# A change to a kernel

A Trainium2 kernel in raw Bass for eight cores. Each change is traced through the code before it is run; then its result is given, and at the end why.

## The inputs

The reference program's inputs, by name, type and shape, before any split over the cores:

~~~text
L0_attn_a_x: float32 [8, 2048, 1024]
L0_attn_a_Wq: float32 [1024, 1024]
L0_attn_a_Wk: float32 [1024, 1024]
L0_attn_a_Wv: float32 [1024, 1024]
L0_attn_b_norm1_w: float32 [1024]
L0_attn_b_Wq: float32 [1024, 1024]
L0_attn_b_Wk: float32 [1024, 1024]
L0_attn_b_Wv: float32 [1024, 1024]
L0_attn_b_beta_w: float32 [1024, 1]
L0_attn_b_beta_b: float32 [1]
L0_attn_b_Wo: float32 [1024, 1024]
L0_attn_b_alpha_logit: float32 [1024]
L0_attn_b_norm2_w: float32 [1024]
L0_attn_b_w_gate: float32 [1024, 2048]
L0_attn_b_w_up: float32 [1024, 2048]
L0_attn_b_w_down: float32 [2048, 1024]
L0_ffn_w_router: float32 [1024]
L0_ffn_W1: float32 [1024, 4096]
L0_ffn_b1: float32 [4096]
L0_ffn_W2: float32 [4096, 1024]
L0_ffn_b2: float32 [1024]
~~~

## The kernel

This version passes the check below. Parts that the changes do not touch are left out, as marked.

~~~python
import numpy as np
import ml_dtypes
from contextlib import ExitStack
import concourse.bass as bass
import concourse.mybir as mybir
from concourse.bass_utils import run_bass_kernel_spmd
F32 = mybir.dt.float32
BF16 = mybir.dt.bfloat16
I32 = mybir.dt.int32
AF = mybir.ActivationFunctionType
ALU = mybir.AluOpType
AX = mybir.AxisListType.X
BF = ml_dtypes.bfloat16
P = 128
B = 8
T = 2048
D = 1024
HID = 2048
FF = 4096
GAMMA = 0.96875
C2 = 256
NT = T // P
# ... lines 23 to 29 stand in the diff
HT = T // 2
def build_consts():
    c = {}
    c['ident16'] = np.eye(P, dtype=np.float32).astype(BF)
    c['ident32'] = np.eye(P, dtype=np.float32)
    c['ones32'] = np.ones((P, P), dtype=np.float32)
    jj = np.arange(P)[:, None]
    ii = np.arange(P)[None, :]
    c['mask_jle'] = (jj <= ii).astype(np.float32).astype(BF)
    c['mask_gt'] = (jj > ii).astype(np.float32).astype(BF)
    c['mask_jlt'] = (jj < ii).astype(np.float32).astype(BF)
    c['ones16'] = np.ones((P, 1), dtype=np.float32).astype(BF)
    tok = np.arange(P)[:, None] + P * np.arange(NT)[None, :]
    c['nlater'] = (T - 1 - tok).astype(np.float32)
    c['tokbig'] = (2 * T + tok).astype(np.float32)
    c['lane16'] = np.tile(np.arange(P, dtype=np.float32), (P, 1)).astype(BF)
    perm = np.zeros((P, 32), dtype=np.float32)
    perm[:, 0:8] = np.arange(8)
    perm[:, 8:15] = P * np.arange(1, 8)
    perm[:, 15:31] = P * np.arange(NT)
    perm[:, 31] = np.arange(P)
    c['perm'] = perm
# ... lines 52 to 58 stand in the diff
    [('ab_m_lst', 3)],
    [('a_wv1', 16), ('ab_xrl1', 64), ('ab_m_xadd', 64)],
    [('a_wq', 16), ('ab_vecs', 80), ('ab_wg0', 16)],
    [('a_wk', 16), ('ab_wv_ld', 16), ('ab_wu0', 16)],
# ... lines 63 to 71 left out
    [('a_ld2', 128), ('ab_bmm', 1), ('ab_m_gmm', 64)],
    [('a_ld3', 128), ('ab_bbv', 1), ('ab_m_umm', 64)],
    [('a_ld4', 128), ('ab_beta', 1), ('ab_m_pev', 64)],
    [('a_ld5', 128), ('ab_vmm', 32)],
# ... lines 76 to 83 stand in the diff
    [('a_qev', 16), ('ab_wos', 1)],
    [('a_stat', 32), ('ab_pmm', 64)],
    [('a_coef', 32), ('ab_pev', 64)],
    [('a_diag', 32), ('ab_invT', 4)],
    [('a_ymm', 32), ('ab_invTe', 4)],
    [('a_ysum', 16), ('ab_invA', 24)],
    [('a_ytr', 16), ('ab_invAe', 24)],
    [('a_yev', 16), ('ab_invC', 24)],
# ... lines 92 to 99 left out
    [('a_xlast', 32)],
# ... lines 101 to 197 left out
class Mem:
# ... lines 199 to 201 left out
    def sb(self, name, shape, dtype):
        return self.es.enter_context(self.nc.sbuf_tensor(name, list(shape), dtype))
    def ps(self, name, shape, dtype=F32):
        return self.es.enter_context(self.nc.psum_tensor(name, list(shape), dtype))
def build_nc():
# ... lines 207 to 212 stand in the diff
    cD = {}
    for nm, arr in consts.items():
        dt = BF16 if arr.dtype == BF else F32
        cD[nm] = nc.dram_tensor('c_' + nm, list(arr.shape), dt, kind='ExternalInput').ap()
    out = nc.dram_tensor('out', [T, D], F32, kind='ExternalOutput').ap()
    sel_dram = nc.dram_tensor('sel_dram', [T, SELW // 2], F32)
    y_dram = nc.dram_tensor('y_dram', [T, D], F32)
    upd_dram = nc.dram_tensor('upd_dram', [T // 2 + 1, D], F32)
    cD['zrow'] = nc.dram_tensor('c_zrow', [1, D], F32, kind='ExternalInput').ap()
# ... lines 222 to 230 stand in the diff
    for line in SIGNALS:
        h = b.es.enter_context(nc.semaphore(line[0][0]))
        base = 0
        for name, count in line:
            handles[name], bases[name], totals[name] = (h, base, count)
            base += count
    def sem(name):
        return handles[name]
    def at(name, count):
        return bases[name] + count
# ... lines 241 to 245 left out
    x_tok = b.sb('x_tok', (P, NT * D), F32)
    cS = {}
    for nm, arr in consts.items():
        dt = BF16 if arr.dtype == BF else F32
        cS[nm] = b.sb('cs_' + nm, arr.shape, dt)
# ... lines 251 to 258 left out
    idx_sel = b.sb('idx_sel', (P, 8), I32)
    w_sel = b.sb('w_sel', (P, 8), F32)
    fb1_s = b.sb('fb1_s', (P, FF // P), F32)
    mv = b.sb('a_mv', (P, 2 * B * NT), F32)
# ... lines 263 to 270 stand in the diff
    bn12 = mv[:, 0:12 * NT]
    ab_v8, ab_rec8, ab_sq8 = (dotw[:, k * 2 * NT:(k + 1) * 2 * NT] for k in range(3))
    m_rec, m_score, m_dot, m_a1, m_a2, m_red, m_nb, m_cum = (coef[:, k * NT:(k + 1) * NT] for k in range(8))
    arena = (nc.sbuf_base + 31) // 32 * 32
    def at_kib(name, shape, dtype, kib):
        return nc.alloc_sbuf_tensor_at(name, list(shape), dtype, offset=arena + int(kib * 1024))
# ... lines 277 to 294 left out
        at_.update(onehot=at_['sdg'], rowv=at_['sdg'] + 4, prm=at_['sdg'] + 5)
    MOD_SHAPE.update(onehot=((P, NT * P), BF16), rowv=((P, 16 * NT), BF16), prm=((P, 18 * NT), F32))
# ... lines 297 to 302 left out
    def stage_psum(name):
        es_ps = ExitStack()
        pa = [es_ps.enter_context(nc.psum_tensor(f'{name}_a{i}', [P, 512], F32)) for i in range(6)]
        pr = es_ps.enter_context(nc.psum_tensor(f'{name}_r', [P, 1024], F32))
        es_ps.close()
# ... lines 308 to 311 left out
    def center_router(v, r_bc):
        v.tensor_reduce(out=m_red[:, 0:1], in_=r_bc[:, :], axis=AX, op=ALU.add)
# ... lines 314 to 318 left out
    def router_dot_tile(v, inv, tt, i):
        ii = v.scalar_tensor_tensor(out=dot_scrs[inv][i % 2], in0=x_tok[:, tt * D:(tt + 1) * D], scalar=1.0, in1=r_bcs[inv][:, :],
# ... lines 321 to 324 left out
    def emit_attn_a():
# ... lines 326 to 329 left out
        x_last = at_kib('x_last', (P, 2 * D), F32, 48)
        ring = at_kib('ring', (P, 2 * NSLOT * D), F32, 48)
        wvd = at_kib('wvd', (P, D), F32, 32)
        s_fm = at_kib('s_fm', (P, 2 * T), F32, 32)
        decay = at_kib('decay', (P, T), F32, 100)
        wvs_bc = at_kib('wvs_bc', (P, D), F32, 112)
        ownln = at_kib('ownln', (P, D), BF16, 116)
# ... lines 337 to 350 stand in the diff
        mps = [es_ps.enter_context(nc.psum_tensor(f'mps{i}', [P, T], F32)) for i in range(2)]
        es_ps.close()
        y_fm3 = y_fm[:, :].rearrange('p (dt t) -> p dt t', dt=ND)
        def x_tile(n):
            slot = n % (2 * NSLOT)
            return ring[:, slot * D:(slot + 1) * D]
        def unit_of(n):
# ... lines 358 to 374 stand in the diff
            def load_unit(u):
                k = u % NSLOT
                s.dma_start(out=ring[:, 2 * k * D:2 * (k + 1) * D].rearrange('p (q d) -> p q d', q=2),
                            in_=x_all[2 * u:2 * u + 2, :, :].rearrange('q p d -> p q d')).then_inc(sem(f'a_ld{k}'), 16)
            load_unit(0)
            for h in range(4):
                s.dma_start(out=wv32[:, 2 * h * D:2 * (h + 1) * D].rearrange('p (k n) -> p k n', k=2),
                            in_=wD['aWv'].rearrange('(k p) n -> p k n', p=P)[:, 2 * h:2 * h + 2, :]).then_inc(sem(f'a_wv{h}'), 16)
            for u in range(1, NUNIT):
                if u >= NSLOT:
                    old = u - NSLOT
# ... lines 386 to 398 stand in the diff
            g.reg_mov(bc2_reg, T - 1)
            g.reg_mov(bcz_reg, T // 2)
            for nm in consts:
                g.dma_start(out=cS[nm][:, :], in_=cD[nm]).then_inc(sem('ld_c'), 16)
            g.wait_ge(sem('a_wvmm'), at('a_wvmm', 1))
            g.dma_start(out=wq16[:, :].rearrange('p (k n) -> p k n', k=ND),
                        in_=wD['aWq'].rearrange('(k p) n -> p k n', p=P)).then_inc(sem('a_wq'), 16)
            g.memset(half4[:, :], 0.5)
            g.drain()
            for gi in range(NGRP):
                tt = gi // 2
# ... lines 410 to 428 stand in the diff
                                in_=wD['aWk'].rearrange('(k p) n -> p k n', p=P)).then_inc(sem('a_wk'), 16)
            g.wait_ge(sem('a_ytr'), at('a_ytr', NT))
            g.dma_start(out=r_bcs[0][:, :], in_=wD['f_router'][0, :].partition_broadcast(P)).then_inc(sem('v0_ldr'), 16)
            g.dma_start(out=b2_bcs[0][:, :], in_=wD['fb2'][0, :].partition_broadcast(P)).then_inc(sem('v0_ldb2'), 16)
            g.dma_start(out=fb1_s[:, :], in_=wD['fb1']).then_inc(sem('ld_fb1'), 16)
            def state_product(c, side):
                tt = c + side * (NT // 2)
                sc = s_fm[:, (c % 2) * T:(c % 2 + 1) * T]
                g.tensor_tensor(out=x_tok[:, tt * D:(tt + 1) * D], in0=x_tok[:, tt * D:(tt + 1) * D],
                                in1=sc[:, side::2], op=ALU.mult).then_inc(sem('a_prod'), 1)
            def add_x(i):
                c, side = divmod(i, 2)
                tt = c + side * (NT // 2)
# ... lines 442 to 448 stand in the diff
                for side in range(2):
                    if c + side >= 2:
                        g.wait_ge(sem('a_dots'), at('a_dots', 2 * (c - 1) + side))
                    state_product(c, side)
                    add_x(2 * c + side)
# ... lines 454 to 456 left out
            g.dma_start(out=mod_buf[0]['w1'][:, :].rearrange('p (k n) -> p k n', k=ND),
                        in_=wD['fW1'].rearrange('(k p) n -> p k n', p=P)[:, :, 0:D]).then_inc(sem('v0_ldw1'), 16)
        @blk.scalar
        def attn_a_scalar(s):
            def stats(gi, between=None):
                js = [j for j in range(4) if j not in bn_tiles(gi)]
                s.drain()
                for q, j in enumerate(js):
                    n = tile_of(gi, j)
                    u = unit_of(n)
                    s.wait_ge(sem(f'a_ld{u % NSLOT}'), at(f'a_ld{u % NSLOT}', 16 * (u // NSLOT + 1)))
                    s.activation(out=scr_s[:, q * D:(q + 1) * D], in_=x_tile(n), func=AF.Identity, scale=-1.0 / D,
                                 accum_out=mv[:, 2 * n:2 * n + 1])
# ... lines 470 to 472 left out
                for q, j in enumerate(js):
                    n = tile_of(gi, j)
                    ii = s.activation(out=scr_s[:, q * D:(q + 1) * D], in_=x_tile(n), func=AF.Square,
                                      bias=mv[:, 2 * n:2 * n + 1], accum_out=mv[:, 2 * n + 1:2 * n + 2])
                ii.then_inc(sem('a_stat'), 1)
            def q_evict(tt):
                s.wait_ge(sem('a_qmm'), at('a_qmm', tt + 1))
                s.activation(out=x_tok[:, tt * D:(tt + 1) * D], in_=qps[:, :], func=AF.Identity, scale=32.0).then_inc(sem('a_qev'), 1)
# ... lines 481 to 485 left out
            for i in (*range(NT - 3), NT - 2, NT - 3, NT - 1):
                c, side = divmod(i, 2)
                tt = c + side * (NT // 2)
# ... lines 489 to 494 left out
                s.activation(out=scr_s[:, 0:D], in_=x_tok[:, tt * D:(tt + 1) * D], func=AF.Identity, scale=1.0 / (32.0 * D),
                             accum_out=ag2[:, 2 * tt:2 * tt + 1])
                s.drain()
                s.activation(out=scr_s[:, D:2 * D], in_=x_tok[:, tt * D:(tt + 1) * D], func=AF.Square, scale=-1.0 / 32.0,
                             bias=ag2[:, 2 * tt:2 * tt + 1], accum_out=ag2[:, 2 * tt + 1:2 * tt + 2]).then_inc(sem('a_tstat'), 1)
        @blk.tensor
        def attn_a_tensor(t):
            t.wait_ge(sem('ld_c'), at('ld_c', total('ld_c')))
            t.wait_ge(sem('a_wvdiag'), at('a_wvdiag', 1))
            for dt in range(ND):
                ii = t.matmul(qps[:, dt * P:(dt + 1) * P], lhsT=cS['ones32'][:, :], rhs=wvd[:, dt * P:(dt + 1) * P],
                              start=True, stop=True)
# ... lines 507 to 530 stand in the diff
                if tt == 0:
                    t.wait_ge(sem('a_wq'), at('a_wq', 16))
                    t.wait_ge(sem('a_coef'), at('a_coef', 1))
                else:
                    t.wait_ge(sem('a_qev'), at('a_qev', tt))
                t.wait_ge(sem('a_ownev'), at('a_ownev', tt + 1))
                for h in range(2):
                    for dt in range(ND):
                        ii = t.matmul(qps[:, h * 512:(h + 1) * 512], lhsT=ownfm[:, dt * P:(dt + 1) * P],
                                      rhs=wq16[:, dt * D + h * 512:dt * D + (h + 1) * 512],
                                      start=(dt == 0), stop=(dt == ND - 1))
# ... lines 542 to 561 stand in the diff
                        ii = t.matmul(mps[c % 2][:, nq * 512:(nq + 1) * 512], lhsT=wk16[:, dt * D + c * P:dt * D + (c + 1) * P],
                                      rhs=y_fm[:, dt * T + nq * 512:dt * T + (nq + 1) * 512],
                                      start=(dt == 0), stop=(dt == ND - 1))
                return ii
            own_project(NT - 1)
            y_transpose(NT - 1)
            t.wait_ge(sem('a_wk'), at('a_wk', 16))
            t.wait_ge(sem('a_yev'), at('a_yev', NT - 1))
            k_products(0, (0, 1)).then_inc(sem('a_mmm'), 1)
            k_products(0, (2,))
            t.wait_ge(sem('a_yev'), at('a_yev', NT))
            k_products(0, (3,)).then_inc(sem('a_mmm'), 1)
            t.wait_ge(sem('a_qev'), at('a_qev', NT))
# ... lines 575 to 580 left out
        def attn_a_vector(v):
            for dt in range(ND):
                if dt % 2 == 0:
                    v.wait_ge(sem(f'a_wv{dt // 2}'), at(f'a_wv{dt // 2}', 16))
                v.tensor_reduce(out=wvs_col[:, dt:dt + 1], in_=wv32[:, dt * D:(dt + 1) * D], axis=AX, op=ALU.add)
            def dots(gi, js):
                for j in js:
                    n = tile_of(gi, j)
                    u = unit_of(n)
                    v.wait_ge(sem(f'a_ld{u % NSLOT}'), at(f'a_ld{u % NSLOT}', 16 * (u // NSLOT + 1)))
                    v.scalar_tensor_tensor(out=scr_v[:, j % 2 * D:(j % 2 + 1) * D], in0=x_tile(n), scalar=1.0, in1=wvs_bc[:, :],
                                           op0=ALU.mult, op1=ALU.mult, accum_out=dotw[:, n:n + 1])
                    if j in bn_tiles(gi):
                        v.bn_stats(sbn[:, 12 * j:12 * j + 6], x_tile(n)[:, 0:512])
                        v.bn_stats(sbn[:, 12 * j + 6:12 * j + 12], x_tile(n)[:, 512:1024])
                v.drain()
            def bn_finish(gi):
                js = bn_tiles(gi)
                for j in js:
                    n = tile_of(gi, j)
                    v.bn_aggr(mv[:, 2 * n:2 * n + 2], sbn[:, 12 * j:12 * j + 12])
                v.drain()
                n0 = tile_of(gi, js[0])
                v.tensor_tensor(out=mv[:, 2 * n0:2 * n0 + 2 * len(js)], in0=mv[:, 2 * n0:2 * n0 + 2 * len(js)],
                                in1=cS['bn_scale'][:, 0:2 * len(js)], op=ALU.mult)
                v.drain()
            def coefs(gi):
                c0 = 4 * gi
                v.wait_ge(sem('a_stat'), at('a_stat', gi + 1))
                v.tensor_scalar(out=inv4[:, 0:4], in0=mv[:, 2 * c0 + 1:2 * c0 + 8:2], scalar1=D * 1e-05, scalar2=None, op0=ALU.add)
                v.drain()
                v.reciprocal(out=inv8[:, c0:c0 + 4], in_=inv4[:, 0:4])
# ... lines 613 to 639 stand in the diff
                else:
                    v.tensor_copy(y_fm3[:, :, tt * P:(tt + 1) * P], try3).then_inc(sem('a_yev'), 1)
            v.wait_ge(sem('ld_c'), at('ld_c', total('ld_c')))
            v.drain()
            for dt in range(ND):
                ii = v.tensor_scalar(out=wvd[:, dt * P:(dt + 1) * P], in0=cS['ident32'][:, :], scalar1=wvs_col[:, dt:dt + 1],
# ... lines 646 to 648 left out
            v.tensor_reduce(out=wvs_mean, in_=qps[:, :], axis=AX, op=ALU.add)
# ... lines 650 to 652 left out
            v.tensor_scalar(out=wvs_bc[:, :], in0=qps[:, :], scalar1=wvs_mean, scalar2=float(D), op0=ALU.add, op1=ALU.mult)
            v.drain()
            for tt in range(NT):
                dots(2 * tt, (0, 1))
# ... lines 657 to 672 stand in the diff
            own_evict(NT - 1)
            y_finish(NT - 1)
            y_evict(NT - 1)
            v.memset(decay[:, 0:2], 0.0)
            v.memset(decay[:, 2:HT + 2], GAMMA)
            v.drain()
            def router_dot(i):
                c, side = divmod(i, 2)
                tt = c + side * (NT // 2)
# ... lines 682 to 700 left out
            v.wait_ge(sem('a_xlast'), at('a_xlast', 32))
            for side in range(2):
                tt = ND - 1 + side * (NT // 2)
                v.tensor_tensor(out=x_tok[:, tt * D:(tt + 1) * D], in0=x_tok[:, tt * D:(tt + 1) * D],
                                in1=s_fm[:, T + side:2 * T:2], op=ALU.mult)
                v.drain()
                v.tensor_tensor(out=x_tok[:, tt * D:(tt + 1) * D], in0=x_tok[:, tt * D:(tt + 1) * D],
                                in1=x_last[:, side * D:(side + 1) * D], op=ALU.add).then_inc(sem('a_xsum'), 1)
# ... lines 709 to 713 left out
    def xn_block(s, tb):
# ... lines 715 to 720 left out
        for tt in range(4 * tb, 4 * tb + 4):
            s.activation(out=rows[:, tt % 4 * SELW:tt % 4 * SELW + D], in_=x_tok[:, tt * D:(tt + 1) * D], func=AF.Identity,
                         scale=st['rstd'][:, tt:tt + 1], bias=st['nmr'][:, tt:tt + 1]).then_inc(sem('v1_xn'), 1)
    def bn_tile_hook(v, tt):
        v.drain()
        v.bn_stats(bn12[:, 12 * tt:12 * tt + 6], x_tok[:, tt * D:tt * D + 512])
        v.bn_stats(bn12[:, 12 * tt + 6:12 * tt + 12], x_tok[:, tt * D + 512:(tt + 1) * D])
    bstat = inv8
# ... lines 729 to 751 left out
    def norm_stats(v, tt):
        v.wait_ge(sem(xin(tt)), at(xin(tt), total(xin(tt))))
        v.bn_stats(bn12[:, 12 * tt:12 * tt + 6], x_tok[:, tt * D:tt * D + 512])
        v.bn_stats(bn12[:, 12 * tt + 6:12 * tt + 12], x_tok[:, tt * D + 512:(tt + 1) * D])
    def norm_group_roots(v, g):
        lo, hi = NORM_GROUPS[g]
        n = hi - lo
        v.drain()
        for tt in range(lo, hi):
# ... lines 761 to 768 left out
        lo, hi = NORM_GROUPS[g]
# ... lines 770 to 772 left out
        lo, hi = NORM_GROUPS[g]
# ... lines 774 to 783 left out
    htr = [es_htr.enter_context(nc.psum_tensor(f'ab_ht{i}', [P, D], BF16)) for i in range(2)]
# ... lines 785 to 793 left out
    def h_evict(v, tt):
        v.wait_ge(sem('ab_htr'), at('ab_htr', tt + 1))
        sb, tl = divmod(tt, 4)
        v.tensor_tensor(out=h_fm[:, sb * 4096:(sb + 1) * 4096].rearrange('p (dt t) -> p dt t', dt=ND)[:, :, tl * P:(tl + 1) * P],
                        in0=htr[tt % 2][:, :].rearrange('p (dt t) -> p dt t', dt=ND),
                        in1=n1w.unsqueeze(2).to_broadcast([P, ND, P]), op=ALU.mult).then_inc(sem('ab_hev'), 1)
    def emit_mod(inv):
# ... lines 801 to 815 left out
        selv = sel_dram.ap()
# ... lines 817 to 824 left out
        es_ps = ExitStack()
        bc = es_ps.enter_context(nc.psum_tensor(V + 'bc', [P, T], F32))
        rk = es_ps.enter_context(nc.psum_tensor(V + 'rk', [P, 512], F32))
        selps = [es_ps.enter_context(nc.psum_tensor(V + f'selps{i}', [P, D], BF16)) for i in range(2)]
        pos = es_ps.enter_context(nc.psum_tensor(V + 'pos', [P, 512], F32))
        es_ps.close()
        es_ps = ExitStack()
        h1ps = [es_ps.enter_context(nc.psum_tensor(V + f'h1ps{i}', [P, 512], F32)) for i in range(4)]
        h2ps = [es_ps.enter_context(nc.psum_tensor(V + f'h2ps{i}', [P, 512], F32)) for i in range(4)]
        es_ps.close()
        @blk.gpsimd
        def mod_gpsimd(g):
# ... lines 837 to 839 left out
            for c in range(8):
                g.indirect_dma_start(out=sel32[:, c * SELW // 2:(c + 1) * SELW // 2], out_offset=None, in_=selv,
                                     in_offset=bass.IndirectOffsetOnAxis(idx_sel[:, c:c + 1], axis=0), bounds_check=bc2_reg,
                                     oob_is_err=True).then_inc(sem(V + f'gat{c}'), 16)
            g.dma_start(out=w2[:, :].rearrange('p (k n) -> p k n', k=ND),
                        in_=wD['fW2'].rearrange('(k p) n -> p k n', p=P)[:, 0:ND, :]).then_inc(sem(V + 'ldw2'), 16)
            for q in range(1, NQ4):
                g.wait_ge(sem(V + 'h1mm'), at(V + 'h1mm', up0[q]))
                g.dma_start(out=w1[:, :].rearrange('p (k n) -> p k n', k=ND),
                            in_=wD['fW1'].rearrange('(k p) n -> p k n', p=P)[:, :, q * D:(q + 1) * D]).then_inc(sem(V + 'ldw1'), 16)
                if inv == 0 and q == 3:
                    for h in range(2):
                        g.wait_ge(sem(V + 'h2mm'), at(V + 'h2mm', 40 + 8 * h))
                        g.dma_start(out=w2[:, :].rearrange('p (k n) -> p k n', k=ND)[:, :, h * 512:(h + 1) * 512],
                                    in_=wD['fW2'].rearrange('(k p) n -> p k n', p=P)[:, q * ND:(q + 1) * ND, h * 512:(h + 1) * 512]).then_inc(sem((V + 'ldw2', V + 'ldw2b')[h]), 16)
                else:
                    g.wait_ge(sem(V + 'h2mm'), at(V + 'h2mm', 16 * q))
                    g.dma_start(out=w2[:, :].rearrange('p (k n) -> p k n', k=ND),
                                in_=wD['fW2'].rearrange('(k p) n -> p k n', p=P)[:, q * ND:(q + 1) * ND, :]).then_inc(sem(V + 'ldw2'), 16)
                if inv == 0 and q == 1:
                    g.dma_start(out=bwk[:, :].rearrange('p (k n) -> p k n', k=ND), in_=wD['bWk'].rearrange('(k p) n -> p k n', p=P)).then_inc(sem('ab_wk_ld'), 16)
                    g.dma_start(out=n1w, in_=wD['b_n1']).then_inc(sem('ab_vecs'), 16)
                    g.dma_start(out=n2w, in_=wD['b_n2']).then_inc(sem('ab_vecs'), 16)
                    g.dma_start(out=alph, in_=wD['b_alpha']).then_inc(sem('ab_vecs'), 16)
                    g.dma_start(out=btw, in_=wD['b_betaw']).then_inc(sem('ab_vecs'), 16)
                    g.dma_start(out=swv_tmp[0:1, 0:1], in_=wD['b_betab']).then_inc(sem('ab_vecs'), 16)
                if inv == 0 and q == 2:
                    g.wait_ge(sem(V + 'h2ev'), at(V + 'h2ev', 16))
                    g.dma_start(out=bwv[:, :].rearrange('p (k n) -> p k n', k=ND), in_=wD['bWv'].rearrange('(k p) n -> p k n', p=P)).then_inc(sem('ab_wv_ld'), 16)
            if inv == 0:
                g.wait_ge(sem('zrow'), at('zrow', 16))
                g.wait_ge(sem(V + 'gidx'), at(V + 'gidx', 1))
                for tt in range(NT):
# ... lines 873 to 877 left out
                    g.indirect_dma_start(out=x_tok[:, tt * D:(tt + 1) * D], out_offset=None, in_=upd_dram.ap()[0:1 + P * min(tt + 1, 8), :],
                                         in_offset=bass.IndirectOffsetOnAxis(idx_add[:, tt:tt + 1], axis=0), bounds_check=bcz_reg,
                                         oob_is_err=True, compute_op=ALU.add).then_inc(sem(xin(tt)), 16)
            else:
                g.wait_ge(sem(V + 'xst'), at(V + 'xst', 64))
                for rt in range(8):
                    g.wait_ge(sem(V + 'h2ev'), at(V + 'h2ev', 48 + 2 * rt + 2))
                    g.indirect_dma_start(out=out, out_offset=bass.IndirectOffsetOnAxis(idx_sel[:, rt:rt + 1], axis=0),
# ... lines 886 to 889 left out
        def mod_sync(s):
# ... lines 891 to 896 left out
            if inv == 0:
                for rt in range(8):
# ... lines 899 to 901 left out
                    s.dma_start(out=upd_dram.ap()[1 + rt * P:1 + (rt + 1) * P, :], in_=acc[:, rt * D:(rt + 1) * D]).then_inc(sem(V + f'upd{rt % 2}'), 16)
            else:
                dv = out.rearrange('(tt p) d -> p tt d', p=P)
                xv = x_tok[:, :].rearrange('p (tt d) -> p tt d', tt=NT)
# ... lines 906 to 911 left out
        def mod_vector(v):
# ... lines 913 to 930 left out
            def score_diag(g):
                v.tensor_tensor(out=sdg[:, g * 512:(g + 1) * 512].rearrange('p (q t) -> p q t', q=4),
                                in0=cS['ident32'][:, :].unsqueeze(1).to_broadcast([P, 4, P]),
                                in1=m_score[:, 4 * g:4 * g + 4].unsqueeze(2).to_broadcast([P, 4, P]), op=ALU.mult).then_inc(sem(V + 'sdiag'), 1)
# ... lines 935 to 961 left out
            def rank_finish():
                v.drain()
                if inv == 0:
# ... lines 965 to 968 left out
                    v.tensor_reduce(out=m_red[:, :], in_=rk[:, 0:256].rearrange('p (j i) -> p i j', j=NT), axis=AX, op=ALU.add)
                else:
# ... lines 971 to 974 left out
                    v.tensor_reduce(out=m_nb[:, :], in_=rk[:, 0:256].rearrange('p (j i) -> p i j', j=NT), axis=AX, op=ALU.add)
# ... lines 976 to 983 left out
            def token_rows():
# ... lines 985 to 989 left out
                v.tensor_tensor(out=prm_ge.rearrange('p (t k) -> p t k', t=NT), in0=prm_pos.unsqueeze(2).to_broadcast([P, NT, 7]),
                                in1=perm[:, 8:15].unsqueeze(1).to_broadcast([P, NT, 7]), op=ALU.is_ge)
                v.drain()
                v.tensor_reduce(out=prm_col, in_=prm_ge.rearrange('p (t k) -> p t k', t=NT), axis=AX, op=ALU.add)
                v.drain()
                v.scalar_tensor_tensor(out=prm_lane, in0=prm_col, scalar=-float(P), in1=prm_pos, op0=ALU.mult, op1=ALU.add)
                v.tensor_tensor(out=prm_oh.rearrange('p (t k) -> p t k', t=NT), in0=prm_col.unsqueeze(2).to_broadcast([P, NT, 8]),
                                in1=perm[:, 0:8].unsqueeze(1).to_broadcast([P, NT, 8]), op=ALU.is_equal)
                v.drain()
                v.tensor_scalar(out=val_p, in0=prm_oh, scalar1=perm[:, 31:32], scalar2=None, op0=ALU.mult)
                v.tensor_tensor(out=val_t.rearrange('p (t k) -> p t k', t=NT), in0=prm_oh.rearrange('p (t k) -> p t k', t=NT),
                                in1=perm[:, 15:31].unsqueeze(2).to_broadcast([P, NT, 8]), op=ALU.mult)
# ... lines 1002 to 1018 left out
            else:
                v.tensor_tensor(out=sdg[:, 0:512].rearrange('p (q t) -> p q t', q=4),
                                in0=cS['ident32'][:, :].unsqueeze(1).to_broadcast([P, 4, P]),
                                in1=m_score[:, NT - 4:NT].unsqueeze(2).to_broadcast([P, 4, P]), op=ALU.mult).then_inc(sem(V + 'sdiag'), 1)
# ... lines 1023 to 1062 left out
        def mod_scalar(s):
# ... lines 1064 to 1073 left out
            for tt in range(NT if inv == 0 else 0):
                s.activation(out=xn[:, tt * SELW:tt * SELW + D], in_=x_tok[:, tt * D:(tt + 1) * D], func=AF.Identity,
# ... lines 1076 to 1211 left out
    es_mtr.enter_context(nc.psum_tensor('ab_mpad', [P, T], F32))
# ... lines 1213 to 1216 left out
        for tt in range(lo, hi):
# ... lines 1218 to 1242 left out
    def m_evict(v, tt):
        v.wait_ge(sem('ab_m_htr'), at('ab_m_htr', tt + 1))
        sb, tl = divmod(tt, 4)
        v.tensor_tensor(out=xfm16[:, sb * 4096:(sb + 1) * 4096].rearrange('p (dt t) -> p dt t', dt=ND)[:, :, tl * P:(tl + 1) * P],
                        in0=mtr[tt % 2][:, :].rearrange('p (dt t) -> p dt t', dt=ND),
                        in1=n2w.unsqueeze(2).to_broadcast([P, ND, P]), op=ALU.mult).then_inc(sem('ab_m_hev'), 1)
    def emit_attnb():
# ... lines 1250 to 1269 left out
        es_ps = ExitStack()
        bank = [es_ps.enter_context(nc.psum_tensor(f'ab_bank{i}', [P, 512], F32)) for i in range(8)]
        es_ps.close()
        es_ps = ExitStack()
# ... lines 1274 to 1282 left out
        def fm_sb(buf, sb, dt, lo=0, hi=512):
# ... lines 1284 to 1331 left out
        def attn_b_gpsimd(g):
            g.wait_ge(sem(V + 'hem'), at(V + 'hem', 4))
            g.wait_ge(sem(V + 'xst0'), at(V + 'xst0', 16))
            g.dma_start(out=bwo.rearrange('p (k n) -> p k n', k=ND), in_=wD['bWo'].rearrange('(k p) n -> p k n', p=P)).then_inc(sem(V + 'wo_ld'), 16)
            g.wait_ge(sem(V + 'hem'), at(V + 'hem', 8))
            g.wait_ge(sem(V + 'xst1'), at(V + 'xst1', 16))
            g.dma_start(out=bwq.rearrange('p (k n) -> p k n', k=ND), in_=wD['bWq'].rearrange('(k p) n -> p k n', p=P)).then_inc(sem(V + 'wq_ld'), 16)
        @blk.sync
        def attn_b_sync(s):
# ... lines 1341 to 1348 left out
            for i in range(NT):
# ... lines 1350 to 1356 left out
                s.dma_start(out=x_tok[:, i * D:(i + 1) * D], in_=y_dram[i * P:(i + 1) * P, :]).then_inc(sem(V + f'xrl{i % 4}'), 16)
        @blk.vector
        def attn_b_vector(v):
# ... lines 1360 to 1425 left out
            for g, kind, lev in INV:
                cols = slice(g * 512, (g + 1) * 512)
                k = 6 * g + lev
                if kind == 'T':
                    v.wait_ge(sem(V + 'invT'), at(V + 'invT', g + 1))
                    v.tensor_copy(inv_pt, bank0h[:, :])
                    v.tensor_tensor(out=inv_mt[:, cols].rearrange('p (q t) -> p q t', q=4), in0=bank0h[:, :].rearrange('p (q t) -> p q t', q=4),
                                    in1=cS['ident16'][:, :].unsqueeze(1).to_broadcast([P, 4, P]), op=ALU.add).then_inc(sem(V + 'invTe'), 1)
# ... lines 1434 to 1604 left out
        def attn_b_tensor(t):
# ... lines 1606 to 1676 left out
            def inv_piece(g, kind, lev):
                k = 6 * g + lev
                blk4 = [slice((4 * g + q) * P, (4 * g + q + 1) * P) for q in range(4)]
                pt4 = [slice(q * P, (q + 1) * P) for q in range(4)]
# ... lines 1681 to 1725 left out
            def s_tile(kind, h, c):
                side = side_of(kind, h, c)
                hi = SROWS if kind == 's' else SROWS + 4
                lo = first_of(hi - 1)
                t.wait_ge(sem(V + f'tev{side}'), at(V + f'tev{side}', tile_no(kind, h, c)))
# ... lines 1731 to 1734 left out
                dst = (bankG, bankQ)[side]
# ... lines 1736 to 1740 left out
                ii.then_inc(sem(V + f'tmm{side}'), 1)
# ... lines 1742 to 1748 left out
            def w_first(i):
                I, il = divmod(i, 4)
                for h in range(2):
                    if i >= 2:
                        t.wait_ge(sem(V + f'uev{h}'), at(V + f'uev{h}', i - 1))
                    if i >= SROWS:
                        if i in BLOCKS and h == 0:
                            for side in range(2):
                                t.wait_ge(sem(V + f'tev{side}'), at(V + f'tev{side}', tile_no(state_of(i), 1, ND - 2 + side) + 1))
# ... lines 1758 to 1829 left out
    def emit_mlp():
# ... lines 1831 to 1834 left out
        def mlp_vector(v):
            for tt in range(14, NT):
                m_evict(v, tt)
            def tile_stats(tt):
                v.drain()
                v.bn_stats(bn12[:, 12 * tt:12 * tt + 6], x_tok[:, tt * D:tt * D + 512])
                v.bn_stats(bn12[:, 12 * tt + 6:12 * tt + 12], x_tok[:, tt * D + 512:(tt + 1) * D])
# ... lines 1842 to 1846 left out
            def block_scores(tb):
# ... lines 1848 to 1857 left out
                v.tensor_tensor(out=rank_bc[:, 12 * P:T].rearrange('p (q t) -> p q t', q=4),
                                in0=cS['ident32'][:, :].unsqueeze(1).to_broadcast([P, 4, P]),
                                in1=m_score[:, lo:hi].unsqueeze(2).to_broadcast([P, 4, P]), op=ALU.mult).then_inc(sem(V + 'm_sdiag'), 1)
# ... lines 1861 to 1872 left out
            for fh in range(2):
                for tb in range(NTB):
# ... lines 1875 to 1884 left out
                    for ttl in range(4):
# ... lines 1886 to 1888 left out
                        for nh in range(2):
                            v.wait_ge(sem(V + 'm_dmm'), at(V + 'm_dmm', 8 * gidx + 2 * ttl + nh + 1))
                            v.drain()
                            xh = x_tok[:, tt * D + nh * 512:tt * D + (nh + 1) * 512]
# ... lines 1893 to 1907 left out
        def mlp_scalar(s):
# ... lines 1909 to 1928 left out
            for tt in range(NT - 4, NT - 1):
                xt, mean, var = x_tok[:, tt * D:(tt + 1) * D], ag2[:, 2 * tt:2 * tt + 1], ag2[:, 2 * tt + 1:2 * tt + 2]
# ... lines 1931 to 1985 left out
        def mlp_gpsimd(g):
            def load_gate(fh):
                g.dma_start(out=wg_buf[:, :].rearrange('p (k n) -> p k n', k=ND), in_=wD['b_gate'].rearrange('(k p) n -> p k n', p=P)[:, :, fh * D:(fh + 1) * D]).then_inc(sem(V + f'wg{fh}'), 16)
            def load_up(fh):
                g.dma_start(out=wu_buf[:, :].rearrange('p (k n) -> p k n', k=ND), in_=wD['b_up'].rearrange('(k p) n -> p k n', p=P)[:, :, fh * D:(fh + 1) * D]).then_inc(sem(V + f'wu{fh}'), 16)
            def load_down(fh):
                g.dma_start(out=wd_buf[:, :].rearrange('p (k n) -> p k n', k=ND), in_=wD['b_down'].rearrange('(k p) n -> p k n', p=P)[:, fh * ND:(fh + 1) * ND, :]).then_inc(sem(V + f'wd{fh}'), 16)
# ... lines 1993 to 1998 left out
            g.dma_start(out=r_bcs[1][:, :], in_=wD['f_router'][0, :].partition_broadcast(P)).then_inc(sem('v1_ldr'), 16)
            load_down(0)
            g.wait_ge(sem(V + 'm_ms'), at(V + 'm_ms', 5))
            g.tensor_tensor(out=ab_rstd[:, NT - 1:NT], in0=ab_ms[:, NT - 1:NT], in1=half1[:, 0:1], op=ALU.pow).then_inc(sem(V + 'm_pow'), 1)
            g.dma_start(out=mod_buf[1]['w1'][:, :].rearrange('p (k n) -> p k n', k=ND),
                        in_=wD['fW1'].rearrange('(k p) n -> p k n', p=P)[:, :, 0:D]).then_inc(sem('v1_ldw1'), 16)
            fill_rows(g, 1)
            for tt in range(NT):
# ... lines 2007 to 2017 left out
                g.dma_start(out=x_tok[:, tt * D:(tt + 1) * D], in_=y_dram[tt * P:(tt + 1) * P, :],
                            accum_op=ALU.add).then_inc(sem(V + f'pk{tt % 4}'), 16)
            for tb in range(NTB - 1):
                g.wait_ge(sem(V + 'm_rec'), at(V + 'm_rec', tb + 1))
                g.tensor_tensor(out=st['rstd'][:, 4 * tb:4 * tb + 4], in0=m_rec[:, 4 * tb:4 * tb + 4], in1=half1[:, :],
                                op=ALU.pow).then_inc(sem(V + 'm_root'), 1)
            g.wait_ge(sem(V + 'm_dmm'), at(V + 'm_dmm', total(V + 'm_dmm')))
            g.dma_start(out=b2_bcs[1][:, :], in_=wD['fb2'][0, :].partition_broadcast(P)).then_inc(sem('v1_ldb2'), 16)
# ... lines 2026 to 2029 left out
def kernel(L0_attn_a_x, L0_attn_a_Wq, L0_attn_a_Wk, L0_attn_a_Wv, L0_attn_b_norm1_w, L0_attn_b_Wq, L0_attn_b_Wk, L0_attn_b_Wv, L0_attn_b_beta_w, L0_attn_b_beta_b, L0_attn_b_Wo, L0_attn_b_alpha_logit, L0_attn_b_norm2_w, L0_attn_b_w_gate, L0_attn_b_w_up, L0_attn_b_w_down, L0_ffn_w_router, L0_ffn_W1, L0_ffn_b1, L0_ffn_W2, L0_ffn_b2):
    x = np.ascontiguousarray(np.asarray(L0_attn_a_x, dtype=np.float32))
    consts = build_consts()
# ... lines 2033 to 2035 left out
    common = {'aWq': np.ascontiguousarray(L0_attn_a_Wq, dtype=np.float32), 'aWk': np.ascontiguousarray(L0_attn_a_Wk, dtype=np.float32), 'aWv': np.ascontiguousarray(L0_attn_a_Wv, dtype=np.float32), 'f_router': np.ascontiguousarray(L0_ffn_w_router, dtype=np.float32).reshape(1, D), 'fW1': np.ascontiguousarray(L0_ffn_W1, dtype=np.float32), 'fb1': np.ascontiguousarray(np.asarray(L0_ffn_b1, dtype=np.float32).reshape(FF // P, P).T), 'fW2': np.ascontiguousarray(L0_ffn_W2, dtype=np.float32), 'fb2': np.ascontiguousarray(L0_ffn_b2, dtype=np.float32).reshape(1, D), 'b_n1': np.ascontiguousarray(np.asarray(L0_attn_b_norm1_w, dtype=np.float32).reshape(D // P, P).T), 'bWq': np.ascontiguousarray(L0_attn_b_Wq, dtype=np.float32), 'bWk': np.ascontiguousarray(L0_attn_b_Wk, dtype=np.float32), 'bWv': np.ascontiguousarray(L0_attn_b_Wv, dtype=np.float32), 'b_betaw': np.ascontiguousarray(np.asarray(L0_attn_b_beta_w, dtype=np.float32).reshape(D // P, P).T), 'b_betab': np.ascontiguousarray(L0_attn_b_beta_b, dtype=np.float32).reshape(1, 1), 'bWo': np.ascontiguousarray(L0_attn_b_Wo, dtype=np.float32), 'b_alpha': np.ascontiguousarray(np.asarray(L0_attn_b_alpha_logit, dtype=np.float32).reshape(D // P, P).T), 'b_n2': np.ascontiguousarray(np.asarray(L0_attn_b_norm2_w, dtype=np.float32).reshape(D // P, P).T), 'b_gate': np.ascontiguousarray(L0_attn_b_w_gate, dtype=np.float32), 'b_up': np.ascontiguousarray(L0_attn_b_w_up, dtype=np.float32), 'b_down': np.ascontiguousarray(L0_attn_b_w_down, dtype=np.float32)}
    for nm, arr in consts.items():
        common['c_' + nm] = np.ascontiguousarray(arr)
    common['c_zrow'] = np.zeros((1, D), dtype=np.float32)
# ... lines 2040 to 2049 stand in the diff
~~~

## The check

Each version is built for the chip and then run in the instruction-level simulator with its race detector on. The run must end, and the outputs must be finite and agree with the reference within bounds. A version can fail by a data race, a semaphore race, a deadlock, NaN or inf, wrong values, a read of memory that it has not written, or a refusal by the build. The simulator fills memory that was never written with NaN and refuses most reads of bytes that still belong to an earlier tile.

## Change 1, to the kernel above

~~~diff
--- before.py
+++ after.py
@@ -23,7 +23,8 @@
 ND = D // P
 NDC = T // C2
 SELW = D + 32
-HB = P // 2
+QB = 4
+QT = P // QB
 NGRP = 2 * NT
 NUNIT = 4 * NT
 NSLOT = 8
@@ -52,7 +53,7 @@
     c['eps_ln'] = np.full((P, 1), 1e-05, dtype=np.float32)
     c['eps_rms'] = np.full((P, 1), 1e-06, dtype=np.float32)
     c['bn_scale'] = np.tile(np.array([-1.0, D], dtype=np.float32), (P, 2))
-    c['stack64'] = np.tile(np.eye(HB, dtype=np.float32), (2, 1))
+    c['sum32'] = np.tile(np.eye(QT, dtype=np.float32), (QB, 1))
     return c
 SIGNALS = [
     [('a_wv0', 16), ('ab_xrl0', 64), ('ab_m_dmm', 64)],
@@ -76,8 +77,7 @@
     [('a_ld6', 128), ('ab_vscan', 32)],
     [('ab_vcast', 32)],
     [('a_ld7', 128), ('ab_kmm', 32)],
-    [('a_ownln', 16), ('ab_kev', 32)],
-    [('a_orst', 16)],
+    [('a_ownln', 32), ('ab_kev', 32)],
     [('a_owntr', 16), ('ab_dgmm', 4)],
     [('a_ownev', 16), ('ab_ssv', 1)],
     [('a_qmm', 16), ('ab_P0', 4)],
@@ -207,6 +207,7 @@
     consts = build_consts()
     nc = bass.Bass('TRN2', target_bir_lowering=False)
     x_all = nc.dram_tensor('x_all', [B * NT, P, D], F32, kind='ExternalInput').ap()
+    x_own = nc.dram_tensor('x_own', [T, D], F32, kind='ExternalInput').ap()
     wD = {}
     for nm, shape in [('aWq', [D, D]), ('aWk', [D, D]), ('aWv', [D, D]), ('f_router', [1, D]), ('fW1', [D, FF]), ('fb1', [P, FF // P]), ('fW2', [FF, D]), ('fb2', [1, D]), ('b_n1', [P, D // P]), ('bWq', [D, D]), ('bWk', [D, D]), ('bWv', [D, D]), ('b_betaw', [P, D // P]), ('b_betab', [1, 1]), ('bWo', [D, D]), ('b_alpha', [P, D // P]), ('b_n2', [P, D // P]), ('b_gate', [D, HID]), ('b_up', [D, HID]), ('b_down', [HID, D])]:
         wD[nm] = nc.dram_tensor(nm, shape, F32, kind='ExternalInput').ap()
@@ -222,9 +223,9 @@
     es = ExitStack()
     with es:
         b = Mem(nc, es)
-        emit(b, consts, cD, wD, x_all, out, sel_dram, upd_dram, y_dram)
+        emit(b, consts, cD, wD, x_all, x_own, out, sel_dram, upd_dram, y_dram)
     return nc
-def emit(b, consts, cD, wD, x_all, out, sel_dram, upd_dram, y_dram):
+def emit(b, consts, cD, wD, x_all, x_own, out, sel_dram, upd_dram, y_dram):
     nc = b.nc
     blk = b.es.enter_context(nc.Block())
     handles, bases, totals = ({}, {}, {})
@@ -263,8 +264,8 @@
     dotw = b.sb('a_dotw', (P, B * NT), F32)
     coef = b.sb('a_coef', (P, B * NT), F32)
     inv4 = b.sb('a_inv4', (P, 4), F32)
-    orst = b.sb('a_orst', (P, NT), F32)
-    half4 = b.sb('a_half4', (P, 1), F32)
+    orst = b.sb('a_orst', (P, QB * NT), F32)
+    half4 = b.sb('a_half4', (P, QB), F32)
     onmr = b.sb('a_onmr', (P, NT), F32)
     inv8 = b.sb('a_inv8', (P, B * NT), F32)
     sbn = b.sb('a_sbn', (P, 24), F32)
@@ -337,14 +338,15 @@
         ownfm = at_kib('ownfm', (P, D), BF16, 118)
         y16 = at_kib('y16', (P, D), BF16, 120)
         scr_v = at_kib('scr_v', (P, 2 * D), BF16, 122)
-        wsum = at_kib('wsum', (P, 2 * P + 6 * HB), F32, 126)
-        scr_s = at_kib('scr_s', (P, 4 * D), BF16, 128.5)
+        wsum = at_kib('wsum', (P, B * QT), F32, 126)
+        scr_s = at_kib('scr_s', (P, 4 * D), BF16, 128)
         wvs_col = yag[:, 0:ND]
         wvs_mean = yag[:, ND:ND + 1]
         es_ps = ExitStack()
-        yps = [es_ps.enter_context(nc.psum_tensor(f'yps{i}', [P, D], F32)) for i in range(2)]
+        yps = es_ps.enter_context(nc.psum_tensor('yps', [P, D], F32))
+        own_turn = es_ps.enter_context(nc.psum_tensor('own_turn', [P, D], BF16))
+        y_turn = es_ps.enter_context(nc.psum_tensor('y_turn', [P, D], BF16))
         qps = es_ps.enter_context(nc.psum_tensor('qps', [P, D], F32))
-        turn = es_ps.enter_context(nc.psum_tensor('turn', [P, D], BF16))
         mps_sum = es_ps.enter_context(nc.psum_tensor('mean_sum', [P, 512], F32))
         es_ps.close()
         es_ps = ExitStack()
@@ -358,17 +360,12 @@
             return n // 2
         def tile_of(gi, j):
             return 4 * gi + j
-        def whole(gi, j):
-            return gi % 2 == 0 and j < 2
-        def lanes_of(gi, j):
-            return slice(0, P) if whole(gi, j) else slice(j % 2 * HB, (j % 2 + 1) * HB)
         def wsum_of(gi, j):
-            lo = P * j if whole(gi, j) else 2 * P + HB * (j - 2 if gi % 2 == 0 else j + 2)
-            return wsum[:, lo:lo + (P if whole(gi, j) else HB)]
+            return wsum[:, (gi % 2 * 4 + j) * QT:(gi % 2 * 4 + j + 1) * QT]
         def bn_tiles(gi):
             if gi % 2 == 0:
                 return ()
-            return (0, 1) if gi // 2 % 4 == 3 else (0,)
+            return (0,)
         @blk.sync
         def attn_a_sync(s):
             s.dma_start(out=upd_dram.ap()[0:1, :], in_=cD['zrow']).then_inc(sem('zrow'), 16)
@@ -386,13 +383,13 @@
                     tt, g = old // 4, old % 4 // 2
                     s.wait_ge(sem('a_ymm'), at('a_ymm', 2 * tt + g + 1))
                     if g == 0:
-                        s.wait_ge(sem('a_ownln'), at('a_ownln', tt + 1))
+                        s.wait_ge(sem('a_ownln'), at('a_ownln', 2 * tt + old % 2 + 1))
                 load_unit(u)
             s.wait_ge(sem('a_ymm'), at('a_ymm', 2 * (NT - 2) + 1))
-            s.wait_ge(sem('a_ownln'), at('a_ownln', NT - 1))
+            s.wait_ge(sem('a_ownln'), at('a_ownln', 2 * (NT - 1)))
             for side in range(2):
                 tt = ND - 1 + side * (NT // 2)
-                s.dma_start(out=x_last[:, side * D:(side + 1) * D], in_=x_all[B * tt, :, :]).then_inc(sem('a_xlast'), 16)
+                s.dma_start(out=x_last[:, side * D:(side + 1) * D], in_=x_own[tt * P:(tt + 1) * P, :]).then_inc(sem('a_xlast'), 16)
         @blk.gpsimd
         def attn_a_gpsimd(g):
             g.reg_mov(bc_reg, T // 2 - 1)
@@ -410,19 +407,22 @@
                 g.wait_ge(sem('a_coef'), at('a_coef', gi + 1))
                 if gi >= 2:
                     g.wait_ge(sem('a_ymm'), at('a_ymm', gi - 1))
+                w0 = gi % 2 * 4 * QT
+                g.tensor_tensor(out=wsum[:, w0:w0 + 4 * QT].rearrange('p (j t) -> p j t', j=4),
+                                in0=cS['sum32'][:, :].unsqueeze(1).to_broadcast([P, 4, QT]),
+                                in1=coef[:, 4 * gi:4 * gi + 4].unsqueeze(2).to_broadcast([P, 4, QT]), op=ALU.mult).then_inc(sem('a_diag'), 1)
                 if gi % 2 == 0:
-                    g.tensor_tensor(out=wsum[:, 0:2 * P].rearrange('p (j t) -> p j t', j=2),
-                                    in0=cS['ident32'][:, :].unsqueeze(1).to_broadcast([P, 2, P]),
-                                    in1=coef[:, 4 * gi:4 * gi + 2].unsqueeze(2).to_broadcast([P, 2, P]), op=ALU.mult)
-                strips = 2 if gi % 2 == 0 else 4
-                w0 = 2 * P if gi % 2 == 0 else 2 * P + 2 * HB
-                g.tensor_tensor(out=wsum[:, w0:w0 + strips * HB].rearrange('p (j t) -> p j t', j=strips),
-                                in0=cS['stack64'][:, :].unsqueeze(1).to_broadcast([P, strips, HB]),
-                                in1=coef[:, 4 * gi + 4 - strips:4 * gi + 4].unsqueeze(2).to_broadcast([P, strips, HB]),
-                                op=ALU.mult).then_inc(sem('a_diag'), 1)
-                if gi % 2 == 0:
-                    g.tensor_tensor(out=orst[:, tt:tt + 1], in0=inv8[:, 4 * gi:4 * gi + 1], in1=half4[:, :],
-                                    op=ALU.pow).then_inc(sem('a_orst'), 1)
+                    g.tensor_tensor(out=orst[:, QB * tt:QB * (tt + 1)], in0=inv8[:, 4 * gi:4 * gi + 4], in1=half4[:, :], op=ALU.pow)
+                    g.drain()
+                    if tt >= 1:
+                        g.wait_ge(sem('a_owntr'), at('a_owntr', tt))
+                    for j in range(QB):
+                        lanes, n = slice(QT * j, QT * (j + 1)), tile_of(gi, j)
+                        ii = g.tensor_scalar(out=ownln[lanes, :], in0=x_tile(n)[lanes, :], scalar1=mv[lanes, 2 * n:2 * n + 1],
+                                             scalar2=orst[lanes, QB * tt + j:QB * tt + j + 1], op0=ALU.add, op1=ALU.mult)
+                        if j % 2 == 1:
+                            ii.then_inc(sem('a_ownln'), 1)
+                        g.drain()
                 if gi == NGRP - 2:
                     g.wait_ge(sem('a_ymm'), at('a_ymm', 2 * (NT - 2) + 2))
                     g.dma_start(out=wk16[:, :].rearrange('p (k n) -> p k n', k=ND),
@@ -442,7 +442,7 @@
                 g.wait_ge(sem('a_prod'), at('a_prod', i + 1))
                 if i >= 4:
                     g.wait_ge(sem(f'a_xadd{i % 4}'), at(f'a_xadd{i % 4}', 16 * (i // 4)))
-                g.dma_start(out=x_tok[:, tt * D:(tt + 1) * D], in_=x_all[B * tt, :, :],
+                g.dma_start(out=x_tok[:, tt * D:(tt + 1) * D], in_=x_own[tt * P:(tt + 1) * P, :],
                             accum_op=ALU.add).then_inc(sem(f'a_xadd{i % 4}'), 16)
             for c in range(ND - 1):
                 g.wait_ge(sem('a_scan'), at('a_scan', 2 * c + 2))
@@ -507,24 +507,24 @@
             ii.then_inc(sem('a_wvmm'), 1)
             def y_rows(gi):
                 tt, g = gi // 2, gi % 2
-                if g == 0 and tt >= 2:
-                    t.wait_ge(sem('a_ysum'), at('a_ysum', tt - 1))
+                if g == 0 and tt >= 1:
+                    t.wait_ge(sem('a_ysum'), at('a_ysum', tt))
                 t.wait_ge(sem('a_diag'), at('a_diag', gi + 1))
                 for h in range(2):
                     for j in range(4):
-                        t.matmul(yps[tt % 2][lanes_of(gi, j), h * 512:(h + 1) * 512], lhsT=wsum_of(gi, j),
-                                 rhs=x_tile(tile_of(gi, j))[:, h * 512:(h + 1) * 512], start=(g == 0 and j == 0), stop=(g == 1 and j >= 2))
+                        t.matmul(yps[QT * j:QT * (j + 1), h * 512:(h + 1) * 512], lhsT=wsum_of(gi, j),
+                                 rhs=x_tile(tile_of(gi, j))[:, h * 512:(h + 1) * 512], start=(g == 0), stop=(g == 1))
                 for j in range(4):
                     n = tile_of(gi, j)
-                    ii = t.matmul(mps_sum[lanes_of(gi, j), tt % 2:tt % 2 + 1], lhsT=wsum_of(gi, j),
-                                  rhs=mv[:, 2 * n:2 * n + 1], start=(g == 0 and j == 0), stop=(g == 1 and j >= 2))
+                    ii = t.matmul(mps_sum[QT * j:QT * (j + 1), tt % 2:tt % 2 + 1], lhsT=wsum_of(gi, j),
+                                  rhs=mv[:, 2 * n:2 * n + 1], start=(g == 0), stop=(g == 1))
                 ii.then_inc(sem('a_ymm'), 1)
             def own_transpose(tt):
-                t.wait_ge(sem('a_ownln'), at('a_ownln', tt + 1))
+                t.wait_ge(sem('a_ownln'), at('a_ownln', 2 * tt + 2))
                 if tt >= 1:
-                    t.wait_ge(sem('a_yev'), at('a_yev', tt))
+                    t.wait_ge(sem('a_ownev'), at('a_ownev', tt))
                 for dt in range(ND):
-                    ii = t.transpose(out=turn[:, dt * P:(dt + 1) * P], in_=ownln[:, dt * P:(dt + 1) * P],
+                    ii = t.transpose(out=own_turn[:, dt * P:(dt + 1) * P], in_=ownln[:, dt * P:(dt + 1) * P],
                                      identity=cS['ident16'][:, :])
                 ii.then_inc(sem('a_owntr'), 1)
             def own_project(tt):
@@ -542,20 +542,21 @@
                 ii.then_inc(sem('a_qmm'), 1)
             def y_transpose(tt):
                 t.wait_ge(sem('a_ysum'), at('a_ysum', tt + 1))
-                t.wait_ge(sem('a_ownev'), at('a_ownev', tt + 1))
+                if tt >= 1:
+                    t.wait_ge(sem('a_yev'), at('a_yev', tt))
                 for dt in range(ND):
-                    ii = t.transpose(out=turn[:, dt * P:(dt + 1) * P], in_=y16[:, dt * P:(dt + 1) * P],
+                    ii = t.transpose(out=y_turn[:, dt * P:(dt + 1) * P], in_=y16[:, dt * P:(dt + 1) * P],
                                      identity=cS['ident16'][:, :])
                 ii.then_inc(sem('a_ytr'), 1)
             y_rows(0)
             for tt in range(1, NT):
+                y_rows(2 * tt - 1)
                 own_transpose(tt - 1)
-                y_rows(2 * tt - 1)
-                own_project(tt - 1)
                 y_transpose(tt - 1)
                 y_rows(2 * tt)
+                own_project(tt - 1)
+            y_rows(2 * NT - 1)
             own_transpose(NT - 1)
-            y_rows(2 * NT - 1)
             def k_products(c, nqs):
                 for nq in nqs:
                     for dt in range(ND):
@@ -613,27 +614,20 @@
                 v.drain()
                 v.tensor_tensor(out=coef[:, c0:c0 + 4], in0=dotw[:, c0:c0 + 4], in1=inv8[:, c0:c0 + 4],
                                 op=ALU.mult).then_inc(sem('a_coef'), 1)
-            def own_norm(tt):
-                n = tile_of(2 * tt, 0)
-                v.wait_ge(sem('a_orst'), at('a_orst', tt + 1))
-                if tt >= 1:
-                    v.wait_ge(sem('a_owntr'), at('a_owntr', tt))
-                v.tensor_scalar(out=ownln[:, :], in0=x_tile(n), scalar1=mv[:, 2 * n:2 * n + 1], scalar2=orst[:, tt:tt + 1],
-                                op0=ALU.add, op1=ALU.mult).then_inc(sem('a_ownln'), 1)
             def own_evict(tt):
                 v.wait_ge(sem('a_owntr'), at('a_owntr', tt + 1))
                 if tt >= 1:
                     v.wait_ge(sem('a_qmm'), at('a_qmm', tt))
-                v.tensor_copy(ownfm[:, :], turn[:, :]).then_inc(sem('a_ownev'), 1)
+                v.tensor_copy(ownfm[:, :], own_turn[:, :]).then_inc(sem('a_ownev'), 1)
             def y_finish(tt):
                 v.wait_ge(sem('a_ymm'), at('a_ymm', 2 * tt + 2))
                 if tt >= 1:
                     v.wait_ge(sem('a_ytr'), at('a_ytr', tt))
-                v.tensor_scalar(out=y16[:, :], in0=yps[tt % 2][:, :], scalar1=mps_sum[:, tt % 2:tt % 2 + 1], scalar2=None,
+                v.tensor_scalar(out=y16[:, :], in0=yps[:, :], scalar1=mps_sum[:, tt % 2:tt % 2 + 1], scalar2=None,
                                 op0=ALU.add).then_inc(sem('a_ysum'), 1)
             def y_evict(tt):
                 v.wait_ge(sem('a_ytr'), at('a_ytr', tt + 1))
-                try3 = turn[:, :].rearrange('p (dt t) -> p dt t', dt=ND)
+                try3 = y_turn[:, :].rearrange('p (dt t) -> p dt t', dt=ND)
                 if tt == 0:
                     v.tensor_copy(y_fm3[:, :, 0:1], try3[:, :, 1:2])
                     v.tensor_copy(y_fm3[:, :, 1:P], try3[:, :, 1:P]).then_inc(sem('a_yev'), 1)
@@ -657,16 +651,14 @@
                 if tt >= 1:
                     coefs(2 * tt - 1)
                 dots(2 * tt, (2, 3))
+                dots(2 * tt + 1, (0, 1))
+                if tt >= 1:
+                    y_finish(tt - 1)
+                bn_finish(2 * tt + 1)
+                coefs(2 * tt)
                 if tt >= 1:
                     own_evict(tt - 1)
-                dots(2 * tt + 1, (0,))
-                coefs(2 * tt)
-                if tt >= 1:
-                    y_finish(tt - 1)
-                dots(2 * tt + 1, (1, 2))
-                bn_finish(2 * tt + 1)
-                own_norm(tt)
-                dots(2 * tt + 1, (3,))
+                dots(2 * tt + 1, (2, 3))
                 if tt >= 1:
                     y_evict(tt - 1)
             coefs(2 * NT - 1)
@@ -2040,10 +2032,12 @@
     in_maps = []
     for c in range(B):
         m = dict(common)
-        own = x[c].reshape(NT, 1, P, D)
-        rest = np.concatenate([x[:c], x[c + 1:]]).reshape(B - 1, NT, P, D).transpose(1, 0, 2, 3)
-        halves = rest[:, 1:].reshape(NT, 3, 2, 2, HB, D).transpose(0, 1, 3, 2, 4, 5).reshape(NT, 6, P, D)
-        m['x_all'] = np.ascontiguousarray(np.concatenate([own, rest[:, :1], halves], axis=1)).reshape(B * NT, P, D)
+        own = x[c].reshape(NT, QB, QT, D)
+        rest = np.concatenate([x[:c], x[c + 1:]]).reshape(B - 1, NT, QB, QT, D)
+        first = np.stack([np.stack([own[:, j] if q == j else rest[q - (q > j), :, j] for q in range(QB)], axis=1) for j in range(QB)], axis=1)
+        second = rest[QB - 1:].transpose(1, 2, 0, 3, 4)
+        m['x_all'] = np.ascontiguousarray(np.stack([first, second], axis=1)).reshape(B * NT, P, D)
+        m['x_own'] = x[c]
         in_maps.append(m)
     res = run_bass_kernel_spmd(nc, in_maps, core_ids=list(range(B)))
     return np.stack([np.asarray(res.results[c]['out']) for c in range(B)], axis=0)
~~~

### Trace

1. The diff in order.
- Constants: `HB` becomes `QB = 4`, `QT = 32`; `stack64` becomes `sum32` [128, 32].
- Signals: `a_ownln` counts 32; `a_orst` goes.
- `x_own` [T, D] is a new DRAM input, passed to `emit`.
- `orst` becomes (P, 64) and `half4` (P, 4).
- `wsum` becomes (P, 256) F32 at 126 KiB; `scr_s` moves to 128. PSUM: one `yps`, plus `own_turn`, `y_turn`, `qps`, `mps_sum`.
- `wsum_of` is cut into strips of 32; `bn_tiles` is always `(0,)` in odd groups.
- Sync: new `a_ownln` thresholds; `x_last` comes from `x_own`.
- GpSimd: one diagonal build per group, and the own-token normalisation moves here.
- `add_x` reads `x_own`.
- TensorE: `y_rows` by quadrant, split turn banks, new issue order.
- VectorE: `own_norm` goes, and the loop is reordered.
- Host: new packing of `x_all`, and `x_own`.

2. Space. `wsum` holds 8*32*4 = 1024 B, so 126 to 127 KiB; `scr_s` holds 8 KiB, 128 to 136, and its old end was 136.5. Fixed tensors change by -128 B (`sum32`), +192 (`orst`) and +12 (`half4`), 76 B in all. PSUM is 2+1+1+2+1 = 7 banks, where the old set took 8. No growth is large enough to sum further.

3. Host packing. `first` stacks q on axis 1 and then j on axis 1: (NT, 4 j, 4 q, 32, D). For q == j the block is `own[:, j]`; otherwise it is rest index `q - (q > j)`, which gives 0, 1, 2. `second` is rest 3 to 6, transposed to (NT, j, batch, 32, D). Stacked and reshaped, tile 8*tt + 4*g + j holds token block j from four batches, own lanes at 32j. All eight batches occur once per block. `sum32` stacks four identities, so `lhsT[p, t]` is coef[p] where p % 32 == t, and the output row 32j+t is the token. Values agree, the `mv` column included.

4. Accumulation. Each j writes `yps[QT * j:QT * (j + 1), ...]`, start partitions 0, 32, 64, 96, with `start=(g == 0)`. Does the start of j=1 clear the bits of j=0? The Trainium skill's PSUM page gives the clear as the bank times the 32-partition quadrants written, so each j has its own region. Group 1 then adds. In `mps_sum` a start in column tt%2 clears the bits of the other column too, but that sum is complete and only its data is read. The TensorE page lists output starts 0/32/64/96 as legal column tiles.

5. The bank handover. `y_rows(2*tt)` waits `a_ysum` >= tt, so `y_finish(tt-1)` has read `yps` and `mps_sum` before either is rewritten. With tt=1 the wait is 1; with tt=15 it is 15. The odd group follows on the same queue. `own_transpose(tt)` waits `a_ownev` >= tt and `y_transpose(tt)` waits `a_yev` >= tt; each turn buffer has its own bank, so an evict of one does not meet a transpose into the other. Then `mps` aliases them: banks 0,1 are `yps`, 2 `own_turn`, 3 `y_turn`. Columns 0,1 come after `y_transpose(15)`, which waited `a_ysum` 16. Column 2 comes after `own_project(15)`, which waited `a_ownev` 16. Column 3 comes after `a_yev` 16. All covered, and the following banks 4,5 (`qps`) come after `a_qev` 16.

6. GpSimd normalisation. Who writes its inputs? `x_tile` is loaded, `mv` written by ScalarE, `inv8` by VectorE; `coefs(gi)` waits `a_stat` gi+1 and follows the dots' load waits, then increments `a_coef`, on which GpSimd waits. `orst` is written by the pow, then `g.drain()`. `half4` is memset to all four columns, then drained. `ownln` is rewritten only after `a_owntr` >= tt, that is, after `own_transpose(tt-1)`. The ops touch SBUF only, and all operands of one j start at the same partition 32j. Increments come at j=1 and j=3 with drains after each op, so 2 per tt: 2, 16 at tt=7, 32 at tt=15. `own_transpose(tt)` waits 2*tt+2, the full row set.

7. `wsum` reuse: half gi%2 is rewritten after `a_ymm` >= gi-1, so `y_rows(gi-2)` is complete, its mean matmuls included since the last of them increments.

8. Ring reuse. For old=0 the threshold is 1, covering j=0,1; for old=1 it is 2, covering j=2,3. For old=28 (tt=7) it is 15. For old%4 of 2 or 3 the tiles have no own reader, and `a_ymm` covers them. `x_last` overlays slot 0, last loaded as unit 56 (tt=14): `a_ymm` 29 and `a_ownln` 30 cover it. `x_own` rows tt*P are the right tokens for `x_last` and `add_x`.

9. VectorE order. `dots(2*tt+1, (0, 1))` does the j=0 `bn_stats` and drains, so `bn_finish` has its data; `coefs(2*tt)` has both dots pairs; `coefs(2*tt-1)` comes next trip after the last pair. `scr_v` halves are separated by the drain in each `dots`.

10. Is there a cycle? Trip tt=1: `coefs(1)` lets GpSimd emit diagonal 2; TensorE runs `y_rows(1)`; `own_transpose(0)` has `a_ownln` 2; `y_finish(0)` sees `a_ymm` 2; `y_transpose(0)` follows; `coefs(2)` lets diagonal 3 and `y_rows(2)` go; `own_evict(0)` needs `a_owntr` 1; `own_project(0)` then runs; `y_evict(0)` needs `a_ytr` 1. At gi=2 GpSimd waits `a_owntr` 1 before diagonal 4, and `own_transpose(0)` needs nothing later. At tt=8, `own_evict(7)` waits `a_qmm` 7, from `own_project(6)`, issued before `y_rows(15)`. At the end, `own_evict(15)` waits `a_qmm` 15, also issued already.

11. One place stays open: `own_project(tt-1)` now follows `y_rows(2*tt)`, which needs `a_stat` 2*tt+1. If ScalarE ran `q_evict(tt-1)` inside `stats(2*tt)`, that would be a circle; inside `stats(2*tt+1)` it would not. The calls of `q_evict` are in left-out lines, so this cannot be settled.

12. Forecast. No printed line breaks. The riskiest new access is GpSimd's read of `x_tile` while the ring is refilled, closed by `s.wait_ge(sem('a_ownln'), at('a_ownln', 2 * tt + old % 2 + 1))`. A pass is expected, the remaining doubt being a deadlock through the unseen eviction order.

Verdict before the run: it passes the check (chance of passing: 76 in 100).

### Result

The version passed the check. It also gave the right result on a Trainium2 chip.

## Why change 1 passed

A near version failed with a data race:

~~~text
PsumBankConflict: PSUM bank conflict (core 0): PE WRITE(mps0) and the earlier Activation READ(qps) both use PSUM bank 2, partitions 0-31, and nothing orders them: the earlier instruction is Activation instruction #240 and engine PE is only synchronized with Activation instructions through #239.
Prior Instruction I-1067 : ACT Activation out=[dt.float32@x_tok_set+15360:[[16384, 128], [1, 1024]]] in=[dt.float32@qps_set:[[1024, 128], [1, 1024]], 0, 32, 0] func=ActivationFunctionType.Identity  update:S[a_qev]++1
[cut]
~~~

From that version to this one:

~~~diff
--- before.py
+++ after.py
@@ -345,7 +345,7 @@
         es_ps = ExitStack()
         yps = es_ps.enter_context(nc.psum_tensor('yps', [P, D], F32))
-        qps = es_ps.enter_context(nc.psum_tensor('qps', [P, D], F32))
         own_turn = es_ps.enter_context(nc.psum_tensor('own_turn', [P, D], BF16))
         y_turn = es_ps.enter_context(nc.psum_tensor('y_turn', [P, D], BF16))
+        qps = es_ps.enter_context(nc.psum_tensor('qps', [P, D], F32))
         mps_sum = es_ps.enter_context(nc.psum_tensor('mean_sum', [P, 512], F32))
         es_ps.close()
~~~

The place that could most easily have broken is the reuse of PSUM banks by `mps`, whose first tile covers banks 0-3 in allocation order. In this version `yps` takes banks 0-1, `own_turn` 2, `y_turn` 3 and `qps` 4-5.

`k_products(0, (2,))` writes bank 2 before TensorE reaches `t.wait_ge(sem('a_qev'), at('a_qev', NT))`. That is safe here: bank 2 was last read by `own_evict(15)`, and `own_project(15)` waited on `a_ownev` 16. Bank 3 waits on `a_yev` 16; banks 0-1 follow `a_ysum` 16.

The near version allocated `qps` right after `yps`, so it took banks 2-3. The message shows the ScalarE read `qps_set` of tile 15 (`x_tok_set+15360` is 15 * 1024), which increments `a_qev`, unordered against PE's write of `mps0` in bank 2; the writer is `k_products(0, (2,))`, the only printed call that writes bank 2 of `mps0` before the `a_qev` wait. Moving one allocation line puts `qps` under the second `mps` tile, as in the earlier kernel, where two `yps` tiles filled banks 0-3.

The rule is in the message and the PSUM page: two engines on one bank and quadrant must be ordered. No printed matmul writes the second `mps` tile before the `a_qev` wait, and TensorE's printed stream is complete up to that wait, so every such write follows it in queue order.

The trace in hindsight. The forecast was right. Step 5 decided it: it placed `own_turn` in bank 2 and `qps` in banks 4-5 and tied each bank to its last reader's count of 16. The printed lines bear out step 5 for banks 4-5 as well, since nothing writes the second `mps` tile before the `a_qev` wait; step 11 left open where `q_evict` is called. The passing run settles that for this version: there is no deadlock. Step 12 ranked the ring refill as the riskiest access, while the near version shows that the allocation order of `qps` was the narrower margin.

To carry over. When PSUM tensors of one stage are reordered or resized under a later stage's aliased tiles, list each bank's last reader and check that the wait on that reader stands before the first matmul that writes the bank.
